# A change to a kernel

A Trainium2 kernel in raw Bass. Each change is traced through the code before it is run; then its result is given, and at the end why.

## The kernel

This version passes the check below. Parts that the changes do not touch are left out, as marked.

~~~python
from contextlib import ExitStack
import numpy as np
import concourse.bass as bass
from concourse import mybir
ALU = mybir.AluOpType
ACT = mybir.ActivationFunctionType
F32 = mybir.dt.float32
F32R = mybir.dt.float32r
BF16 = mybir.dt.bfloat16
U32 = mybir.dt.uint32
I32 = mybir.dt.int32
AX = mybir.AxisListType
P = 128
BATCH, SEQ = 16, 256
PAIR = 2
TOK = PAIR * SEQ
TILES = TOK // P
PASSES = BATCH // PAIR
HEADS, HD = 16, 8
GROUPS, QUAD = 4, 32
HPG = HEADS // GROUPS
V1 = HD + 1
V2 = 2 * V1
EXPERTS = 8
# ... lines 25 to 27 left out
MQH, MQD = 4, 32
MV1 = MQD + 1
BANKS = 4
# ... lines 31 to 38 left out
STAGES = {
# ... lines 40 to 53 left out
    "causal2": [("g", 1)] + HEADED,
    "mlp": [("g", 1), ("router", EXPERTS), ("up", FF0), ("down", FF0)],
    "arccos": [("q", P), ("k", P), ("v", P), ("o", P), ("bq", 1), ("bk", 1), ("bv", P), ("bo", 1)],
# ... lines 57 to 62 stand in the diff
        first, names = at, {}
        for name, width in parts:
            names[name] = (at, width)
# ... lines 66 to 68 left out
class Turn:
    def __init__(self, register, shift):
        self.register, self.shift = register, shift
    def count(self, per_pass, more):
        fixed = self.shift * per_pass + more
        return fixed if self.register is None else self.register * per_pass + fixed
class Signal:
    def __init__(self, sem, counts, ahead=0):
        self.sem, self.base, self.total, self.ahead = sem, {}, 0, ahead
        for stage in sorted(counts, key=ORDER.index):
            self.base[stage] = self.total
            self.total += counts[stage]
    def at(self, turn, stage, n=1):
        return turn.count(self.total, self.ahead + self.base[stage] + n)
    def before(self, turn):
        return turn.count(self.total, self.ahead)
ORDER = ["load", "causal0", "moe0", "causal1", "mqa", "moe1", "linear", "causal2", "mlp",
         "arccos", "qlora", "block0_in", "block0", "block1_in", "block1", "block2_in", "block2"]
CAUSAL = ("causal0", "causal1", "causal2")
# ... lines 88 to 106 stand in the diff
RESID = ["load", "causal0", "moe0", "causal1", "mqa", "moe1", "linear", "causal2", "mlp", "arccos",
         "block0_in", "block0", "block1_in", "block1", "block2_in", "block2"]
MROUNDS = PAIR * 3
MSETS = MROUNDS * 2
ESETS = PAIR * HPG
TRIOS = (3, 3, 2)
CSETS = GROUPS * len(TRIOS)
HEADW = SEQ + P
QSETS = PAIR * 2
UNITS = PAIR * 2
# ... lines 117 to 146 stand in the diff
    for half in halves:
        for _ in half:
            pass
# ... lines 150 to 183 stand in the diff
        self.wbc = self.qk
        self.v18 = sb("v18", [P, TILES, HEADS, V2])
        self.v9 = self.v18[:, :, :, 0:V1]
        if self.front:
            self.rden = sb("rden", [P, PAIR, 2 * MQH])
# ... lines 189 to 206 stand in the diff
        self.part_hi = scratch[:, 6 * TOK:7 * TOK]
        self.parts = {s: [parts[:, j * TOK:(j + 1) * TOK] for j in range(HPG)] for s in HEADED_STAGES}
        self.parts["arccos"] = [] if self.front else [self.y[:], self.z[:], self.sq[:], self.cen[:]]
# ... lines 210 to 216 left out
        self.gate = scratch[:, 5 * TOK:7 * TOK].rearrange("p (s t) -> p s t", s=2)
        self.lg, self.pr, self.t8, self.wtok = (sb(n, [P, TILES, EXPERTS]) for n in ("lg", "pr", "t8", "wtok"))
# ... lines 219 to 225 stand in the diff
        self.resid = signal("resid", {r: 1 for r in RESID}, ahead=1)
        self.norm_mean = signal("norm_mean", {n: 1 for n in centred})
# ... lines 228 to 238 left out
        self.q_ready = signal("q_ready", {s: 2 for s in HEADED_STAGES + ("arccos",)} | {"mqa": 1})
        self.k_ready = signal("k_ready", {s: 2 for s in HEADED_STAGES + ("arccos",)} | {"mqa": 1})
        self.v_ready = signal("v_ready", {s: 1 for s in ATTENTION})
        self.max_ps = signal("max_ps", {s: MSETS for s in CAUSAL} | {"mqa": 2 * TILES})
        self.max_done = signal("max_done", {s: MSETS for s in CAUSAL} | {"mqa": 2 * TILES})
        self.max_pair = signal("max_pair", {s: 1 for s in CAUSAL + ("mqa",)})
        self.negm_high = signal("negm_high", {s: 1 for s in CAUSAL + ("mqa",)})
        self.negm_ps = signal("negm_ps", {s: 1 for s in CAUSAL + ("mqa",)})
        self.negm_ready = signal("negm_ready", {s: 1 for s in CAUSAL + ("mqa",)})
        self.score_ps = signal("score_ps", {s: CSETS for s in CAUSAL} | {"linear": 2 * ESETS, "mqa": QSETS, "arccos": 2 * UNITS})
# ... lines 249 to 295 left out
        return self.z if stage in ("mqa", "causal2") else self.x
def build(nc, x_dram, w_dram, qw_dram, out_dram):
    cols, width = columns()
    with ExitStack() as ctx:
        def sb(name, shape, dt=F32):
            return ctx.enter_context(nc.sbuf_tensor(name, shape, dt))
        def sem(name):
# ... lines 303 to 336 stand in the diff
            src, _, centred, _, _, gain = NORMS[n]
            yield
            if centred:
                yield
                pe.wait_ge(*source(h, turn, n))
                nc.tensor.matmul(h.ps[:, centre_bank(n), :], C("centre"), h.buf[src][:], start=True, stop=True)\
                    .then_inc(h.norm_mean.sem, 1)
# ... lines 344 to 350 stand in the diff
            src, _, centred, eps, _, _ = NORMS[n]
            yield
# ... lines 353 to 356 left out
            else:
                yield
                act.wait_ge(*source(h, turn, n))
                nc.scalar.activation(h.sq[:], h.buf[src][:], ACT.Square).then_inc(h.norm_sq.sem, 1)
# ... lines 361 to 364 left out
            if n in TWICE:
                nc.scalar.activation(h.cen[:], h.ps[:, 1, :], ACT.Ln, scale=RMS_SCALE, bias=C("eps56")).then_inc(h.norm_ln.sem, 1)
                nc.scalar.activation(h.sq[:], h.ps[:, 1, :], ACT.Ln, bias=C(eps)).then_inc(h.norm_ln.sem, 1)
# ... lines 368 to 370 left out
            else:
                nc.scalar.activation(h.sq[:], h.ps[:, 1, :], ACT.Ln, bias=C(eps)).then_inc(h.norm_ln.sem, 1)
# ... lines 373 to 375 left out
        def norm_dve(dve, h, turn, n):
            src, dst, centred, _, _, gain = NORMS[n]
            yield
# ... lines 379 to 389 stand in the diff
                centred_x = h.ps[:, centre_bank(n), :]
                nc.vector.scalar_tensor_tensor(out=h.buf[dst][:], in0=centred_x, scalar=W(gain, "g"), in1=h.cen[:],
# ... lines 392 to 395 left out
            elif centred:
                nc.vector.tensor_tensor(h.buf[dst][:], h.ps[:, centre_bank(n), :], h.sq[:], ALU.mult).then_inc(h.norm_out.sem, 1)
# ... lines 398 to 403 stand in the diff
            for t in range(TILES):
                last = nc.tensor.matmul(h.ps[:, bank, t * n:(t + 1) * n], h.xn[:, t * P:(t + 1) * P], w,
                                        start=True, stop=True)
# ... lines 407 to 413 stand in the diff
                    pe.wait_ge(h.norm_out.sem, h.norm_out.at(turn, s, 2))
                last = nc.tensor.matmul(h.ps[:, g, :], W(s, "q")[:, g * P:(g + 1) * P], h.xn[:], start=True, stop=True)
# ... lines 416 to 428 left out
        def high_act(act, ps, high, sign, done):
            nc.scalar.activation(high.bitcast(F32R), ps, ACT.Copy, scale=C(sign)).then_inc(done.sem, 1)
# ... lines 431 to 433 left out
        def headed_project_act(act, h, turn, s):
            for i, (ps_sig, sign, high) in enumerate(((h.q_ps, "q_sign", h.q_high), (h.k_ps, "k_sign", h.k_high))):
                yield
                for c in range(2):
                    two = slice(2 * c, 2 * c + 2)
                    yield
                    act.wait_ge(ps_sig.sem, ps_sig.at(turn, s, c + 1))
                    if s == "linear":
                        nc.scalar.activation(h.rect[:, two, :], h.ps[:, two, :], ACT.Relu).then_inc(h.rect_ready.sem, 1)
# ... lines 443 to 450 left out
            nc.scalar.activation(h.v18[:].rearrange("p t h (c d) -> p (t h) c d", c=2)[:, :, :, 0:HD],
                                 values.unsqueeze(2).broadcast_to([P, TILES * HEADS, 2, HD]), ACT.Copy).then_inc(h.v_ready.sem, 1)
# ... lines 453 to 458 left out
        def split_queries_dve(dve, h, turn, s, src):
            for c in range(2):
                two = slice(2 * c, 2 * c + 2)
# ... lines 462 to 464 left out
        def split_keys_dve(dve, h, turn, s, src):
            for c in range(2):
                two = slice(2 * c, 2 * c + 2)
# ... lines 468 to 470 left out
        def mset(m):
            b, part, js = m // 6, m // 2 % 3, slice(2 * (m % 2), 2 * (m % 2) + 2)
# ... lines 473 to 507 left out
        def max_dve(dve, h, turn, s):
            for m in range(MSETS):
                yield
                b, qt, keys, g0, ng, js = mset(m)
                yield
                dve.wait_ge(h.max_ps.sem, h.max_ps.at(turn, s, m + 1))
                into = max_columns(h, slice(2 * b + qt, 2 * b + qt + 1), 0)[:, 0, js, g0:g0 + ng]
                nc.vector.tensor_reduce(into, h.ps[:, js, :].rearrange("p j (g k) -> p j g k", k=keys),
                                        AX.X, ALU.max, negate=True).then_inc(h.max_done.sem, 1)
            yield from max_end_dve(dve, h, turn, s, MSETS)
# ... lines 518 to 526 left out
        def trio(e):
            g, i = e // len(TRIOS), e % len(TRIOS)
            first = sum(TRIOS[:i])
# ... lines 530 to 606 left out
        def linear_pv_pe(pe, h, turn, s, e):
# ... lines 608 to 616 left out
            for g in range(GROUPS):
                hd = HPG * g + j
                out = h.ps[rows(g, V2), 3, b * SEQ:(b + 1) * SEQ]
                first, second = h.v18[:, 2 * b, hd, :], h.v18[:, 2 * b + 1, hd, :]
# ... lines 621 to 676 left out
        def heads_out_pe(pe, h, turn, s):
            yield
            pe.wait_ge(h.part_ready.sem, h.part_ready.at(turn, s, UNITS if s == "arccos" else HPG))
            for bank, pick, done in ((1, "den", h.den_ps), (0, "dense", h.yT_ps)):
                for j in range(HPG):
                    if s == "arccos":
                        part, chosen = h.parts[s][j], C(pick)[:, j * P:(j + 1) * P]
                    else:
                        part, chosen = h.split_parts[:, j * TOK:(j + 1) * TOK], picks[pick][:, j * P:(j + 1) * P]
                    last = nc.tensor.matmul(h.ps[:, bank, :], chosen, part, start=(j == 0), stop=(j == HPG - 1))
                last.then_inc(done.sem, 1)
            yield
            pe.wait_ge(h.yT_ready.sem, h.yT_ready.at(turn, s))
            nc.tensor.matmul(h.ps[:, 1, :], W(s, "o"), h.xn[:], start=True, stop=True).then_inc(h.o_ps.sem, 1)
        def heads_out_act(act, h, turn, s):
# ... lines 692 to 696 left out
            if s == "linear":
                nc.scalar.activation(recip, h.ps[:, 1, :], ACT.Ln, bias=C("lin_eps")).then_inc(h.den_ln.sem, 1)
# ... lines 699 to 703 left out
        def heads_out_dve(dve, h, turn, s):
# ... lines 705 to 707 left out
            nc.vector.tensor_tensor(h.xn[:], h.ps[:, 0, :], h.recip[s], ALU.mult).then_inc(h.yT_ready.sem, 1)
            yield from residual_dve(dve, h, turn, s)
        def residual_dve(dve, h, turn, s):
# ... lines 711 to 713 left out
            if s == "arccos":
                nc.vector.scalar_tensor_tensor(out=r[:], in0=h.ps[:, 1, :], scalar=W(s, "bo"), in1=r[:],
                                               op0=ALU.add, op1=ALU.add).then_inc(h.resid.sem, 1)
            else:
                nc.vector.tensor_tensor(r[:], r[:], h.ps[:, 1, :], ALU.add).then_inc(h.resid.sem, 1)
# ... lines 719 to 761 left out
        def mqa_out_pe(pe, h, turn, s):
# ... lines 763 to 769 left out
            nc.tensor.matmul(h.ps[:, 1, :], W(s, "o"), h.xn[:], start=True, stop=True).then_inc(h.o_ps.sem, 1)
        def mqa_out_act(act, h, turn, s):
            yield
            act.wait_ge(h.yT_ps.sem, h.yT_ps.at(turn, s))
# ... lines 774 to 780 stand in the diff
            values_pe(h, 2, W(s, "v"), MQD)
            for m in range(TILES):
# ... lines 783 to 857 left out
        def mqa_dve(dve, h, turn, s):
# ... lines 859 to 871 left out
                yield
                yield from mqa_norm_dve(dve, h, turn, s, b)
# ... lines 874 to 880 stand in the diff
            values_pe(h, 2, W(s, "v"), P)
            yield
            for i, (bank, square) in enumerate(((3, h.sq), (0, h.cen))):
                yield
                pe.wait_ge(h.arc_sq.sem, h.arc_sq.at(turn, s, i + 1))
                nc.tensor.matmul(h.ps[:, bank, :], C("blk8"), square[:], start=True, stop=True).then_inc(h.arc_norm_ps.sem, 1)
# ... lines 887 to 938 left out
        def arccos_act(act, h, turn, s):
# ... lines 940 to 956 left out
            for i, (sign, high) in enumerate((("q_sign", h.q_high), ("k_sign", h.k_high))):
                yield
                for c in range(2):
                    two = slice(2 * c, 2 * c + 2)
# ... lines 961 to 965 left out
            for u in range(UNITS):
                cosines = h.cosines[:, u % 2, :]
# ... lines 968 to 980 left out
        def arccos_sums_dve(dve, h, turn, s, u):
            yield
            dve.wait_ge(h.arc_pass.sem, h.arc_pass.at(turn, s, ARC_STEPS * (u + 1)))
            for kt in range(2):
                nc.vector.tensor_reduce(
                    h.nsum[:, kt, :].rearrange("p (g2 j) -> p j g2", g2=2),
                    h.cosines[:, u % 2, kt * 4 * TOK:(kt + 1) * 4 * TOK].rearrange("p (j g2 q) -> p j g2 q", g2=2, q=SEQ),
                    AX.X, ALU.add).then_inc(h.nsum_step.sem, 1)
# ... lines 989 to 999 left out
        def arccos_dve(dve, h, turn, s):
            yield
            dve.wait_ge(h.v_ps.sem, h.v_ps.at(turn, s))
            nc.vector.tensor_tensor(h.v9[:, :, :, 0:HD].rearrange("p t h d -> p (t h) d"),
                                    h.ps[:, 2, :].rearrange("p (h d) -> p h d", d=HD),
                                    W(s, "bv").unsqueeze(1).broadcast_to([P, TILES, P])
                                    .rearrange("p t (h d) -> p t h d", d=HD), ALU.add).then_inc(h.v_ready.sem, 1)
# ... lines 1007 to 1039 left out
                if 0 < u <= UNITS:
                    yield
            yield from heads_out_dve(dve, h, turn, s)
# ... lines 1043 to 1049 stand in the diff
            last.then_inc(h.logits_ps.sem, 1)
            if s == "moe0":
                yield
# ... lines 1053 to 1075 left out
        def router_act(act, h, turn, s):
# ... lines 1077 to 1091 left out
            else:
                yield
                act.wait_ge(h.wbc_ps.sem, h.wbc_ps.at(turn, s))
                nc.scalar.activation(h.wbc[:, 0:BANKS, :], h.ps[:], ACT.Copy).then_inc(h.wbc_ready.sem, 1)
        def router_dve(dve, h, turn, s):
            n = 0
            def step(ins, then_max=False):
# ... lines 1099 to 1102 left out
                if then_max:
                    dve.sem_inc(wait_carrier)
# ... lines 1105 to 1126 left out
            first, second = t8[:, :, 0:1], t8[:, :, 1:2]
# ... lines 1128 to 1166 left out
        def moe0_pe(pe, h, turn, s):
            yield from router_pe(pe, h, turn, s)
            w1, w2 = W(s, "w1"), W(s, "w2")
            for f in range(FSETS + 1):
# ... lines 1171 to 1181 left out
                if f > 0:
                    e, part = (f - 1) // 2, (f - 1) % 2
# ... lines 1184 to 1204 left out
        def moe0_dve(dve, h, turn, s):
            yield from router_dve(dve, h, turn, s)
            for e in range(EXPERTS):
# ... lines 1208 to 1214 left out
                nc.vector.scalar_tensor_tensor(out=h.tmp, in0=h.ps[:, 2 + e % 2, :], scalar=W(s, "b2")[:, e:e + 1],
                                               in1=h.wbc[:, e, :], op0=ALU.add, op1=ALU.mult).then_inc(h.ffn_taken.sem, 1)
# ... lines 1217 to 1219 left out
                nc.vector.tensor_tensor(h.x[:], h.x[:], h.tmp, ALU.add).then_inc(done.sem, 1)
# ... lines 1221 to 1249 left out
        def moe1_dve(dve, h, turn, s):
            yield from router_dve(dve, h, turn, s)
            for e in range(EXPERTS + 2):
# ... lines 1253 to 1262 left out
                if e > 0:
# ... lines 1264 to 1273 left out
                    yield
                    dve.wait_ge(h.ffn_taken.sem, h.ffn_taken.at(turn, s, f + 1))
# ... lines 1276 to 1283 stand in the diff
                yield
                if f > 0:
# ... lines 1286 to 1308 left out
        def mlp_dve(dve, h, turn, s):
# ... lines 1310 to 1316 left out
            nc.vector.tensor_tensor(h.z[:], h.z[:], h.tmp, ALU.add).then_inc(h.ffn_added.sem, 1)
            yield
            dve.wait_ge(h.ffn_added.sem, h.ffn_added.at(turn, s))
            nc.vector.tensor_tensor(h.x[:], h.x[:], h.z[:], ALU.add).then_inc(h.resid.sem, 1)
        def block_pe(pe, h, turn, s):
            i = int(s[-1])
            yield
            if i == 0:
                yield
                pe.wait_ge(h.norm_out.sem, h.norm_out.at(turn, "qlora"))
            else:
                pe.wait_ge(h.resid.sem, h.resid.at(turn, f"block{i - 1}"))
# ... lines 1329 to 1335 left out
        def block_act(act, h, turn, s):
# ... lines 1337 to 1342 left out
            nc.scalar.activation(h.sq[:], h.xn[:], ACT.Gelu, scale=W("qlora", "gamma")[:, i:i + 1],
                                 bias=W("qlora", "beta")[:, i:i + 1]).then_inc(h.gelu_ready.sem, 1)
        def block_dve(dve, h, turn, s):
# ... lines 1346 to 1349 left out
            nc.vector.tensor_scalar(h.y[:], h.ps[:, 2, :], bias[:, 2 * i:2 * i + 1], None, ALU.add).then_inc(h.resid.sem, 1)
# ... lines 1351 to 1354 left out
            nc.vector.scalar_tensor_tensor(out=out[:], in0=h.ps[:, 3, :], scalar=bias[:, 2 * i + 1:2 * i + 2],
                                           in1=h.z[:], op0=ALU.add, op1=ALU.add).then_inc(done.sem, 1)
            if i == 2:
                yield
                dve.wait_ge(h.lin_sum.sem, h.lin_sum.at(turn, s))
                nc.vector.tensor_tensor(h.z[:], h.x[:], h.y[:], ALU.add).then_inc(h.resid.sem, 1)
# ... lines 1361 to 1364 left out
            in_table[0] = name
        def run(eng, runs, stage_of, before_back=None):
# ... lines 1367 to 1431 stand in the diff
            pe.wait_ge(consts_ready, CONSTS)
            run(pe, PE_RUNS, {"norm": norm_pe, "causal": headed_pe, "linear": headed_pe, "mqa": mqa_pe, "moe0": moe0_pe,
                     "moe1": moe1_pe, "mlp": mlp_pe, "arccos": arccos_pe, "block": block_pe}, lora_pe)
        @block.scalar
        def _(act):
            act.wait_ge(loaded["const"], 16)
            act.wait_ge(consts_ready, CONSTS)
            run(act, ACT_RUNS, {"norm": norm_act, "causal": headed_act, "linear": headed_act, "mqa": mqa_act, "moe0": moe0_act,
# ... lines 1440 to 1446 stand in the diff
            dve.wait_ge(loaded["lora"], 16)
# ... lines 1448 to 1454 stand in the diff
            dve.wait_ge(loaded["const"], 16)
            dve.wait_ge(loaded["masks"], 16)
            nc.vector.tensor_copy(ident_bf[:], C("ident")).then_inc(consts_ready, 1)
            nc.vector.tensor_copy(mask_q[:], W("masks", "mask_q")).then_inc(consts_ready, 1)
            nc.vector.tensor_copy(before_bf[:], W("masks", "before")).then_inc(consts_ready, 1)
            nc.vector.tensor_copy(max_rows[:], C("max_rows")).then_inc(consts_ready, 1)
# ... lines 1461 to 1468 stand in the diff
    p = np.arange(P)
    head, dim = p // HD, p % HD
# ... lines 1471 to 1473 left out
    den = np.zeros((P, HPG, P), np.float32)
    for first in (0, V1):
        den[QUAD * (head // HPG) + first + HD, head % HPG, p] = 1.0
    dense = np.zeros((P, HPG, P), np.float32)
    for first in (0, V1):
# ... lines 1479 to 1487 left out
    return {"ident": np.eye(P, dtype=np.float32), "blk8": (head[:, None] == head[None, :]).astype(np.float32),
# ... lines 1489 to 1494 left out
            "iota": np.tile(np.arange(EXPERTS, dtype=np.float32), (P, 1)), "eps5": col(1e-5), "eps6": col(1e-6), "eps56": col(1e-11),
            "half": col(0.5), "one": col(1.0), "ln1024": col(np.log(1024.0)), "lin_eps": col(LIN_EPS), "den": den.reshape(P, -1), "dense": dense.reshape(P, -1)}
def _quadrants(w, rows_first):
    heads = w.reshape(P, HPG, GROUPS, HD).transpose(0, 2, 1, 3) if rows_first else w.reshape(P, GROUPS, HPG, HD)
    return np.tile(heads[:, :, :, None, :], (1, 1, 1, QUAD // HD, 1)).reshape(P, GROUPS * P)
# ... lines 1500 to 1506 left out
def kernel(**inputs):
# ... lines 1508 to 1516 left out
    both = {n: np.concatenate([a[f"L1_ffn_e{n}"], a[f"L1_ffn_s{n}"][None]], 0) for n in ("W1", "W2", "W3")}
    parts = {
# ... lines 1519 to 1524 left out
        "mqa": {"g": a["L1_ffn_g1"][:, None], "q": a["L1_ffn_Wq"].T, "k": np.tile(a["L1_ffn_Wkc"].T, (1, MQH)),
# ... lines 1526 to 1545 left out
    args.append(nc.dram_tensor("out_dram", (P, BATCH * SEQ), F32, kind="ExternalOutput").ap())
# ... lines 1547 to 1550 left out
~~~

## The check

Each version is built for the chip and then run in the instruction-level simulator with its race detector on. The run must end, and the outputs must be finite and agree with the reference within bounds. A version can fail by a data race, a semaphore race, a deadlock, NaN or inf, wrong values, a read of memory that it has not written, or a refusal by the build. The simulator fills memory that was never written with NaN and refuses most reads of bytes that still belong to an earlier tile. The race detector takes semaphore waits and drains, with what follows from them, as order. Queue order serves between TensorE's matmuls and transposes, except in the row-tile case below; on another engine it does not order a compute instruction's write after an earlier compute instruction's read, whatever the distance. It also counts as data races, when nothing orders them, two engines on one PSUM bank and 32-partition quadrant, reads included; two matmuls from different row tiles of one tiling mode into one bank and quadrant; and two Pool instructions in which different Q7 cores both read or both write the same 16 partitions, the cores being counted from each operand's start partition. A wait on an engine's compute instruction covers its earlier compute instructions. Most reads of SBUF or PSUM bytes last written under another tensor's name are refused, padding included.

## Change 1, to the kernel above

~~~diff
--- before.py
+++ after.py
@@ -57,6 +57,8 @@
     "qlora": [("bias", 6), ("gamma", 3), ("beta", 3)],
 }
 ONCE = ("masks", "lora")
+LOADS = {"const": ("const",), "masks": ("masks",), "first": ("causal0",), "moe0": ("moe0",), "front": ("causal1", "mqa", "moe1"),
+         "lora": ("lora",), "back": ("qlora", "linear"), "late": ("causal2", "mlp", "arccos")}
 def columns():
     out, at = {}, 0
     for stage, parts in STAGES.items():
@@ -88,19 +90,19 @@
 HEADED_STAGES = ("causal0", "causal1", "linear", "causal2")
 ATTENTION = HEADED_STAGES + ("mqa", "arccos")
 NORMS = {
-    "causal0": ("x", "xn", True, "eps5", ("resid", "load"), None),
-    "moe0": ("x", "xn", True, "eps5", ("resid", "causal0"), None),
-    "causal1": ("x", "xn", True, "eps5", ("resid", "moe0"), None),
-    "mqa": ("x", "xn", True, "eps5", ("resid", "causal1"), "mqa"),
-    "moe1": ("z", "xn", False, "eps6", ("resid", "mqa"), "moe1"),
-    "linear": ("x", "xn", True, "eps5", ("handed", "moe1"), None),
-    "causal2": ("x", "xn", True, "eps5", ("resid", "linear"), "causal2"),
-    "mlp": ("z", "xn", False, "eps6", ("resid", "causal2"), "mlp"),
-    "arccos": ("x", "xn", True, "eps5", ("resid", "mlp"), None),
-    "qlora": ("x", "z", True, "eps5", ("resid", "arccos"), None),
-    "block0": ("y", "xn", True, "eps5", ("resid", "block0_in"), None),
-    "block1": ("y", "xn", True, "eps5", ("resid", "block1_in"), None),
-    "block2": ("y", "xn", True, "eps5", ("resid", "block2_in"), None),
+    "causal0": ("x", "xn", True, "eps5", "load", None),
+    "moe0": ("x", "xn", True, "eps5", "causal0", None),
+    "causal1": ("x", "xn", True, "eps5", "moe0", None),
+    "mqa": ("x", "xn", True, "eps5", "causal1", "mqa"),
+    "moe1": ("z", "xn", False, "eps6", "mqa", "moe1"),
+    "linear": ("x", "xn", True, "eps5", "load", None),
+    "causal2": ("x", "xn", True, "eps5", "linear", "causal2"),
+    "mlp": ("z", "xn", False, "eps6", "causal2", "mlp"),
+    "arccos": ("x", "xn", True, "eps5", "mlp", None),
+    "qlora": ("x", "z", True, "eps5", "arccos", None),
+    "block0": ("y", "xn", True, "eps5", "block0_in", None),
+    "block1": ("y", "xn", True, "eps5", "block1_in", None),
+    "block2": ("y", "xn", True, "eps5", "block2_in", None),
 }
 TWICE = ("mqa", "causal2")
 RMS_SCALE = 1.0 + 1e-6
@@ -117,30 +119,19 @@
 UHEADS = HEADS // 2
 ARC_STEPS = 6
 FSETS = EXPERTS * 2
-PE_RUNS = (
-    1, 2, 1, 1, 1, 2, 2, 2, 2, 1, 2, 2, 2, 10, 1, 8, 1, 8, 1, 3, 3, 1, 2, 2, 2, 3, 2, 2, 1, 1, 1, 1, 1, 2, 2, 2,
-    1, 1, 1, 1, 1, 1, 1, 1, 1, 1, 1, 2, 2, 2, 1, 3, 2, 1, 2, 2, 1, 2, 1, 2, 1, 2, 1, 2, 2, 2, 1, 2, 1, 2, 2, 2,
-    1, 1, 1, 4, 1, 2, 2, 3, 1, 1, 2, 2, 2, 3, 1, 4, 1, 1, 1, 1, 2, 3, 1, 1, 2, 1, 1, 1, 2, 2, 1, 2, 2, 2, 1, 14,
-    3, 1, 2, 1, 2, 2, 1, 1, 1, 2, 2, 2, 1, 1, 1, 1, 4, 1, 2, 2, 2, 1, 1, 1, 5, 3, 2, 1, 1, 1, 4, 1, 70,
-)
-ACT_RUNS = (
-    1, 3, 2, 3, 3, 5, 3, 4, 2, 1, 1, 22, 2, 3, 2, 1, 2, 2, 14, 2, 2, 2, 2, 2, 1, 2, 2, 5, 2, 5, 2, 2, 3, 5, 2,
-    2, 3, 2, 1, 7, 2, 4, 7, 5, 4, 3, 4, 2, 4, 3, 4, 7, 5, 3, 3, 3, 4, 3, 12, 28, 15, 3, 2, 2, 3, 3, 4, 2, 1, 3,
-    1, 9, 2, 2, 2, 3, 2, 1, 72,
-)
-DVE_RUNS = (
-    1, 1, 1, 2, 2, 3, 3, 2, 3, 1, 4, 4, 2, 3, 2, 4, 4, 1, 4, 1, 4, 3, 4, 3, 2, 12, 2, 18, 2, 2, 2, 4, 4, 2, 3,
-    1, 2, 1, 1, 3, 2, 3, 2, 4, 2, 4, 2, 7, 2, 3, 1, 1, 1, 1, 1, 2, 1, 26, 2, 2, 3, 2, 2, 1, 1, 2, 5, 1, 4, 1, 4,
-    2, 10, 1, 5, 1, 1, 2, 2, 3, 74,
-)
+REGION = 67392
+PE_RUNS = {"fronts": (), "both": (), "backs": ()}
+ACT_RUNS = {"fronts": (), "both": (), "backs": ()}
+DVE_RUNS = {"fronts": (), "both": (), "backs": ()}
 FRONT = [("norm", "causal0"), ("causal", "causal0"), ("norm", "moe0"), ("moe0", "moe0"), ("norm", "causal1"),
          ("causal", "causal1"), ("norm", "mqa"), ("mqa", "mqa"), ("norm", "moe1"), ("moe1", "moe1")]
 BACK = [("norm", "linear"), ("linear", "linear"), ("norm", "causal2"), ("causal", "causal2"),
         ("norm", "mlp"), ("mlp", "mlp"), ("norm", "arccos"), ("arccos", "arccos"), ("norm", "qlora"),
         ("block", "block0"), ("block", "block1"), ("block", "block2")]
 def weave(runs, halves):
-    for half in halves:
-        next(half)
+    if runs:
+        for half in halves:
+            next(half)
     for i, steps in enumerate(runs):
         for _ in range(steps):
             next(halves[i % 2], None)
@@ -150,34 +141,48 @@
 def in_turn(parts, turn, stage_of):
     for kind, name in parts:
         yield from stage_of[kind](turn, name)
+class Region:
+    def __init__(self, nc, ctx, name, size):
+        self.nc, self.ctx, self.name, self.size = nc, ctx, name, size
+        ctx.enter_context(nc.sbuf_tensor(f"{name}_region", [P, size // 4], F32))
+        self.base = nc.sbuf_base - size
+        self.ps = ctx.enter_context(nc.psum_tensor(f"{name}_ps", [P, BANKS, 512], F32))
+        self.sems, self.spent = {}, {}
+    def sem(self, sig):
+        if sig not in self.sems:
+            self.sems[sig] = self.ctx.enter_context(self.nc.semaphore(f"{self.name}_{sig}"))
+        return self.sems[sig]
 class Half:
-    def __init__(self, nc, ctx, name, parts):
-        stages = {n for _, n in parts} | {f"block{i}_in" for i in range(3)} | {"load"}
-        self.front = parts is FRONT
+    def __init__(self, region, name, parts, passes):
+        nc = region.nc
+        stages = {n for _, n in parts} | {"load"}
+        self.front, self.region, self.passes = parts is FRONT, region, passes
         if not self.front:
-            stages -= {"load"}
-        else:
-            stages -= {f"block{i}_in" for i in range(3)}
+            stages |= {f"block{i}_in" for i in range(3)}
         norms = [n for kind, n in parts if kind == "norm"] + [n for kind, n in parts if kind == "block"]
-        def sb(buf, shape, dt=F32):
-            return ctx.enter_context(nc.sbuf_tensor(f"{name}_{buf}", shape, dt))
+        def sb(buf, shape, dt=F32, size=4):
+            out = nc.alloc_sbuf_tensor_at(f"{name}_{buf}", shape, dt, offset=region.base + used[0])
+            used[1] = used[0]
+            used[0] += -(-size * int(np.prod(shape[1:])) // 32) * 32
+            assert used[0] <= region.size
+            return out
         def rounded(buf, shape, first=0):
-            return nc.alloc_sbuf_tensor_at(f"{name}_{buf}", shape, F32R, offset=last_at[0] + 4 * first)
-        def at_last(buf, shape):
-            out = sb(buf, shape)
-            last_at[0] = nc.sbuf_base - 4 * int(np.prod(shape[1:]))
-            return out
-        last_at = [0]
+            return nc.alloc_sbuf_tensor_at(f"{name}_{buf}", shape, F32R, offset=region.base + used[1] + 4 * first)
+        used = [0, 0]
         def signal(sig, counts, ahead=0):
             mine = {s: n for s, n in counts.items() if s in stages}
-            return Signal(ctx.enter_context(nc.semaphore(f"{name}_{sig}")), mine, ahead) if mine else None
-        self.ps = ctx.enter_context(nc.psum_tensor(f"{name}_ps", [P, BANKS, 512], F32))
+            if not mine:
+                return None
+            out = Signal(region.sem(sig), mine, region.spent.get(sig, ahead))
+            region.spent[sig] = out.ahead + passes * out.total
+            return out
+        self.ps = region.ps
         self.x = sb("x", [P, TOK])
         self.z = sb("z", [P, TOK])
         self.xn = sb("xn", [P, TOK])
         self.cen = sb("cen", [P, TOK])
         self.sq = sb("sq", [P, TOK])
-        self.qk = at_last("qk", [P, 2 * GROUPS, TOK])
+        self.qk = sb("qk", [P, 2 * GROUPS, TOK])
         qkr = rounded("qkr", [P, 2 * GROUPS, TOK])
         self.q4, self.k4 = self.qk[:, 0:GROUPS, :], self.qk[:, GROUPS:, :]
         self.q4r, self.k4r = qkr[:, 0:GROUPS, :], qkr[:, GROUPS:, :]
@@ -189,18 +194,17 @@
             self.v33 = sb("v33", [P, TILES, MV1])
             self.xin = sb("xin", [P, TOK])
             scratch = sb("scratch", [P, 7 * TOK])
-            parts = at_last("parts", [P, HPG * TOK])
+            parts = sb("parts", [P, HPG * TOK])
             self.split_parts = rounded("split_parts", [P, HPG * TOK])
             self.negm, self.maxTr = sb("negm", [P, TILES, P]), sb("maxTr", [P, TOK], F32R)
             self.ytok = scratch[:, 6 * TOK:7 * TOK].rearrange("p (t c) -> p t c", t=TILES)
         else:
             self.vs = sb("vs", [P, 2, UHEADS, V1])
             self.nsum = sb("nsum", [P, 2, UHEADS])
-            scratch = at_last("cosines", [P, 2 * 2 * UHEADS * SEQ])
+            scratch = sb("cosines", [P, 2 * 2 * UHEADS * SEQ])
             self.cosines = scratch[:, :].rearrange("p (u c) -> p u c", u=2)
             self.maxTr = rounded("maxTr", [P, TOK], 13 * TOK)
             self.split_parts = rounded("split_parts", [P, HPG * TOK], 8 * TOK)
-            self.scratch = scratch
             parts = scratch[:, 8 * TOK:12 * TOK]
             self.negm = scratch[:, 12 * TOK:13 * TOK].rearrange("p (t c) -> p t c", t=TILES)
             self.y = sb("y", [P, TOK])
@@ -219,7 +223,7 @@
         if self.front:
             self.ixf, self.oh1, self.oh2, self.ohs = (sb(n, [P, TILES, EXPERTS]) for n in ("ixf", "oh1", "oh2", "ohs"))
             self.ix = sb("ix", [P, TILES, EXPERTS], U32)
-            self.ohs_bf = sb("ohs_bf", [P, TILES, EXPERTS], BF16)
+            self.ohs_bf = sb("ohs_bf", [P, TILES, EXPERTS], BF16, 2)
         self.s1, self.s2, self.s3, self.s4 = (sb(n, [P, TILES, 1]) for n in ("s1", "s2", "s3", "s4"))
         self.buf = {"x": self.x, "z": self.z, "xn": self.xn, "y": None if self.front else self.y}
         centred = [n for n in norms if NORMS[n][2]]
@@ -303,34 +307,47 @@
             return ctx.enter_context(nc.semaphore(name))
         skip = cols["const"][0]
         wts = sb("wts", [P, width - skip])
+        wts_base = nc.sbuf_base - 4 * (width - skip)
+        picks = {}
+        for n in ("den", "dense"):
+            first = cols["const"][2][n][0] - skip
+            picks[n] = nc.alloc_sbuf_tensor_at(f"picks_{n}", [P, HPG * P], F32R, offset=wts_base + 4 * first)
         weff = sb("weff", [P, 6 * P])
+        weff_int = nc.alloc_sbuf_tensor_at("weff_int", [P, 6 * P], I32, offset=nc.sbuf_base - 4 * 6 * P)
         ident_bf, mask_q, before_bf, ones_bf = (
             sb(n, [P, P], BF16) for n in ("ident_bf", "mask_q", "before_bf", "ones_bf"))
-        zero_bf = sb("zero_bf", [P, 1], BF16)
+        zero_bf, spare = sb("zero_bf", [P, 1], BF16), sb("spare", [P, 1])
         max_rows = sb("max_rows", [P, GROUPS], F32R)
-        picks = {n: sb(f"picks_{n}", [P, HPG * P], F32R) for n in ("den", "dense")}
-        front, back = Half(nc, ctx, "front", FRONT), Half(nc, ctx, "back", BACK)
-        once = back.scratch[:, 0:skip]
-        qint = back.scratch[:, skip:skip + 6 * P].bitcast(I32)
+        handed = [sb(f"handed{i}", [P, TOK]) for i in range(2)]
+        one, two = Region(nc, ctx, "one", REGION), Region(nc, ctx, "two", REGION)
+        one_front, two_front = Half(one, "front", FRONT, PASSES - 1), Half(two, "front2", FRONT, 1)
+        two_back, one_back = Half(two, "back", BACK, PASSES - 1), Half(one, "back2", BACK, 1)
+        def once_at(s):
+            first = cols["arccos" if s == "masks" else "causal2"][0] - skip
+            return wts[:, first:first + cols[s][1] - cols[s][0]]
         def W(stage, name):
             at, n = cols[stage][2][name]
-            return once[:, at:at + n] if stage in ONCE else wts[:, at - skip:at - skip + n]
+            if stage in ONCE:
+                return once_at(stage)[:, at - cols[stage][0]:at - cols[stage][0] + n]
+            return wts[:, at - skip:at - skip + n]
         def C(name):
             return W("const", name)
-        loaded = {s: sem(f"loaded_{s}") for s in STAGES}
+        loaded = {g: sem(f"loaded_{g}") for g in LOADS}
+        group = {s: g for g, stages in LOADS.items() for s in stages}
         qint_loaded = sem("qint_loaded")
         consts_ready = sem("consts_ready")
         wait_carrier = sem("wait_carrier")
         dequant_step = sem("dequant_step")
         lora_ps = sem("lora_ps")
         weff_ready = sem("weff_ready")
-        xin_loaded = sem("xin_loaded")
+        xin_loaded = {one_front: sem("xin_loaded"), two_front: sem("xin2_loaded")}
+        moved = sem("moved")
         out_stored = sem("out_stored")
+        def weights_of(s):
+            return loaded[group[s]], 16 * len(LOADS[group[s]])
         block = ctx.enter_context(nc.Block())
         def source(h, turn, n):
-            kind, after = NORMS[n][4]
-            sig = {"resid": h.resid, "handed": front.resid}[kind]
-            return sig.sem, sig.at(turn, after)
+            return h.resid.sem, h.resid.at(turn, NORMS[n][4])
         def centre_bank(n):
             return 3 if n in TWICE else 0
         def norm_pe(pe, h, turn, n):
@@ -344,7 +361,7 @@
             yield
             if gain:
                 yield
-                pe.wait_ge(loaded[gain], 16)
+                pe.wait_ge(*weights_of(gain))
             pe.wait_ge(h.norm_sq.sem, h.norm_sq.at(turn, n))
             nc.tensor.matmul(h.ps[:, 1, :], C("mean"), h.sq[:], start=True, stop=True).then_inc(h.norm_var.sem, 1)
         def norm_act(act, h, turn, n):
@@ -379,11 +396,13 @@
             if n == "causal0":
                 yield
                 dve.wait_ge(h.resid.sem, h.resid.before(turn))
-                dve.wait_ge(xin_loaded, turn.count(16, 16))
+                dve.wait_ge(xin_loaded[h], turn.count(16, 16))
                 nc.vector.tensor_copy(h.x[:], h.xin[:]).then_inc(h.resid.sem, 1)
-            if n == "causal2":
+            if n == "causal2" and h is two_back:
                 yield
                 dve.wait_ge(out_stored, turn.count(16, 16))
+            if n == "linear":
+                yield from take_over_dve(dve, h, turn)
             yield
             dve.wait_ge(h.norm_rstd.sem, h.norm_rstd.at(turn, n))
             if n in TWICE:
@@ -398,6 +417,21 @@
             else:
                 nc.vector.scalar_tensor_tensor(out=h.buf[dst][:], in0=h.buf[src][:], scalar=W(gain, "g"), in1=h.sq[:],
                                                op0=ALU.mult, op1=ALU.mult).then_inc(h.norm_out.sem, 1)
+        def take_over_dve(dve, h, turn):
+            yield
+            dve.wait_ge(h.resid.sem, h.resid.before(turn))
+            dve.wait_ge(two_front.resid.sem, two_front.resid.at(Turn(None, 0), "moe1"))
+            if h is one_back:
+                dve.wait_ge(one_front.resid.sem, one_front.resid.at(Turn(None, PASSES - 2), "moe1"))
+                nc.vector.tensor_copy(h.x[:], handed[1][:]).then_inc(h.resid.sem, 1)
+                return
+            dve.wait_ge(one_front.resid.sem, one_front.resid.at(turn, "moe1"))
+            dve.wait_ge(moved, turn.count(1, 1))
+            nc.vector.tensor_copy(h.x[:], handed[0][:]).then_inc(h.resid.sem, 1)
+            if turn.register is not None:
+                yield
+                dve.wait_ge(h.resid.sem, h.resid.at(turn, "load"))
+                nc.vector.tensor_copy(handed[0][:], handed[1][:]).then_inc(moved, 1)
         def rows(j, n):
             return slice(QUAD * j, QUAD * j + n)
         def values_pe(h, bank, w, n):
@@ -407,7 +441,7 @@
             last.then_inc(h.v_ps.sem, 1)
         def headed_project_pe(pe, h, turn, s):
             yield
-            pe.wait_ge(loaded[s], 16)
+            pe.wait_ge(*weights_of(s))
             pe.wait_ge(h.norm_out.sem, h.norm_out.at(turn, s))
             for g in range(GROUPS):
                 if g == centre_bank(s) and s in TWICE:
@@ -774,7 +808,7 @@
             nc.scalar.activation(h.xn[:], h.ps[:, 0, :], ACT.Copy).then_inc(h.yT_ready.sem, 1)
         def mqa_pe(pe, h, turn, s):
             yield
-            pe.wait_ge(loaded[s], 16)
+            pe.wait_ge(*weights_of(s))
             pe.wait_ge(h.norm_out.sem, h.norm_out.at(turn, s))
             nc.tensor.matmul(h.ps[:, 0, :], W(s, "q"), h.xn[:], start=True, stop=True).then_inc(h.q_ps.sem, 1)
             nc.tensor.matmul(h.ps[:, 1, :], W(s, "k"), h.xn[:], start=True, stop=True).then_inc(h.k_ps.sem, 1)
@@ -874,7 +908,7 @@
             yield from residual_dve(dve, h, turn, s)
         def arccos_pe(pe, h, turn, s):
             yield
-            pe.wait_ge(loaded[s], 16)
+            pe.wait_ge(*weights_of(s))
             pe.wait_ge(h.norm_out.sem, h.norm_out.at(turn, s))
             nc.tensor.matmul(h.ps[:, 0, :], W(s, "q"), h.xn[:], start=True, stop=True).then_inc(h.q_ps.sem, 1)
             nc.tensor.matmul(h.ps[:, 1, :], W(s, "k"), h.xn[:], start=True, stop=True).then_inc(h.k_ps.sem, 1)
@@ -1043,7 +1077,7 @@
         def router_pe(pe, h, turn, s):
             yield
             pe.wait_ge(h.norm_out.sem, h.norm_out.at(turn, s))
-            pe.wait_ge(loaded[s], 16)
+            pe.wait_ge(*weights_of(s))
             for t in range(TILES):
                 last = nc.tensor.matmul(h.ps[:, 0, t * EXPERTS:(t + 1) * EXPERTS], h.xn[:, t * P:(t + 1) * P],
                                         W(s, "router"), start=True, stop=True)
@@ -1276,8 +1310,10 @@
                     nc.vector.tensor_tensor(h.z[:], h.z[:], h.tmp, ALU.add).then_inc(h.ffn_added.sem, 1)
             yield
             dve.wait_ge(h.ffn_added.sem, h.ffn_added.at(turn, s, EXPERTS + 1))
-            dve.wait_ge(back.resid.sem, back.resid.before(turn))
-            nc.vector.tensor_tensor(back.x[:], h.x[:], h.z[:], ALU.add).then_inc(h.resid.sem, 1)
+            into = handed[0] if h is one_front and turn.register is None else handed[1]
+            if turn.register is not None:
+                dve.wait_ge(moved, turn.count(1, 1))
+            nc.vector.tensor_tensor(into[:], h.x[:], h.z[:], ALU.add).then_inc(h.resid.sem, 1)
         def mlp_pe(pe, h, turn, s):
             yield from router_pe(pe, h, turn, s)
             for f in range(3):
@@ -1367,65 +1403,70 @@
             def half(h, parts, turn):
                 return in_turn(parts, turn, {kind: lambda t, s, f=f: f(eng, h, t, s) for kind, f in stage_of.items()})
             table(None)
-            weave((), [half(front, FRONT, Turn(None, 0))])
+            weave(runs["fronts"], [half(one_front, FRONT, Turn(None, 0)), half(two_front, FRONT, Turn(None, 0))])
             table(None)
             if before_back:
                 before_back(eng)
-            with eng.Fori(0, PASSES - 1) as i:
-                weave(runs, [half(front, FRONT, Turn(i, 1)), half(back, BACK, Turn(i, 0))])
+            with eng.Fori(0, PASSES - 2) as i:
+                weave(runs["both"], [half(one_front, FRONT, Turn(i, 1)), half(two_back, BACK, Turn(i, 0))])
             table(None)
-            weave((), [half(back, BACK, Turn(None, PASSES - 1))])
+            weave(runs["backs"], [half(two_back, BACK, Turn(None, PASSES - 2)), half(one_back, BACK, Turn(None, 0))])
         @block.sync
         def _(sp):
             def load(s):
                 first, end, _ = cols[s]
-                into = once[:, first:end] if s in ONCE else wts[:, first - skip:end - skip]
-                sp.dma_start(into, w_dram[:, first:end]).then_inc(loaded[s], 16)
+                into = once_at(s) if s in ONCE else wts[:, first - skip:end - skip]
+                sp.dma_start(into, w_dram[:, first:end]).then_inc(loaded[group[s]], 16)
             def load_x(p, tokens):
                 if not isinstance(p, Turn):
                     p = Turn(None, p)
-                sp.wait_ge(front.resid.sem, front.resid.at(p, "load"))
+                sp.wait_ge(one_front.resid.sem, one_front.resid.at(p, "load"))
                 sp.sem_inc(wait_carrier)
-                sp.dma_start(front.xin[:], x_dram[:, tokens]).then_inc(xin_loaded, 16)
-            def store(p, tokens):
-                sp.wait_ge(back.resid.sem, back.resid.at(p, "block2"))
+                sp.dma_start(one_front.xin[:], x_dram[:, tokens]).then_inc(xin_loaded[one_front], 16)
+            def store(h, p, tokens):
+                sp.wait_ge(h.resid.sem, h.resid.at(p, "block2"))
                 sp.sem_inc(wait_carrier)
-                sp.dma_start(out_dram[:, tokens], back.z[:]).then_inc(out_stored, 16)
+                sp.dma_start(out_dram[:, tokens], h.z[:]).then_inc(out_stored, 16)
             load("const")
             load("masks")
-            sp.dma_start(front.xin[:], x_dram[:, 0:TOK]).then_inc(xin_loaded, 16)
+            sp.dma_start(one_front.xin[:], x_dram[:, 0:TOK]).then_inc(xin_loaded[one_front], 16)
+            sp.dma_start(two_front.xin[:], x_dram[:, TOK:2 * TOK]).then_inc(xin_loaded[two_front], 16)
             for s in ("causal0", "moe0", "causal1", "mqa", "moe1"):
                 load(s)
-            load_x(0, slice(TOK, 2 * TOK))
+            load_x(0, slice(2 * TOK, 3 * TOK))
             load("lora")
-            sp.dma_start(qint, qw_dram).then_inc(qint_loaded, 16)
-            for s in ("qlora", "linear", "causal2", "mlp", "arccos"):
+            sp.dma_start(weff_int[:], qw_dram).then_inc(qint_loaded, 16)
+            for s in ("qlora", "linear"):
                 load(s)
-            with sp.Fori(0, PASSES - 2) as i:
-                load_x(Turn(i, 1), bass.ds(i * TOK + 2 * TOK, TOK))
-                store(Turn(i, 0), bass.ds(i * TOK, TOK))
-            for p in range(PASSES - 2, PASSES):
-                store(Turn(None, p), slice(p * TOK, (p + 1) * TOK))
+            sp.wait_ge(weff_ready, 1)
+            sp.sem_inc(wait_carrier)
+            for s in ("causal2", "mlp", "arccos"):
+                load(s)
+            with sp.Fori(0, PASSES - 3) as i:
+                load_x(Turn(i, 1), bass.ds(i * TOK + 3 * TOK, TOK))
+                store(two_back, Turn(i, 0), bass.ds(i * TOK, TOK))
+            for p in range(PASSES - 3, PASSES - 1):
+                store(two_back, Turn(None, p), slice(p * TOK, (p + 1) * TOK))
+            store(one_back, Turn(None, 0), slice((PASSES - 1) * TOK, PASSES * TOK))
             sp.wait_ge(out_stored, (PASSES + 1) * 16)
         @block.gpsimd
         def _(pool):
-            nc.gpsimd.memset(front.v18[:], 1.0).then_inc(consts_ready, 1)
-            nc.gpsimd.memset(back.v18[:], 1.0).then_inc(consts_ready, 1)
+            for h in (one_front, two_front):
+                nc.gpsimd.memset(h.v18[:], 1.0).then_inc(consts_ready, 1)
+                nc.gpsimd.memset(h.negm[:], 0.0).then_inc(consts_ready, 1)
+                nc.gpsimd.memset(h.v33[:], 1.0).then_inc(consts_ready, 1)
             nc.gpsimd.memset(zero_bf[:], 0.0).then_inc(consts_ready, 1)
-            nc.gpsimd.memset(front.negm[:], 0.0).then_inc(consts_ready, 1)
-            nc.gpsimd.memset(back.negm, 0.0).then_inc(consts_ready, 1)
-            nc.gpsimd.memset(front.v33[:], 1.0).then_inc(consts_ready, 1)
-            nc.gpsimd.memset(back.z[:], 0.0).then_inc(out_stored, 16)
-        CONSTS = 13
+            nc.gpsimd.memset(spare[:], 0.0).then_inc(out_stored, 16)
+        CONSTS = 14
         def lora_pe(pe):
             pe.wait_ge(loaded["lora"], 16)
             for i in range(6):
-                last = nc.tensor.matmul(back.ps[:, i // 4, i % 4 * P:(i % 4 + 1) * P],
+                last = nc.tensor.matmul(two_back.ps[:, i // 4, i % 4 * P:(i % 4 + 1) * P],
                                         W("lora", "la")[0:RANK, i * P:(i + 1) * P],
                                         W("lora", "lb")[0:RANK, i * P:(i + 1) * P], start=True, stop=True)
             last.then_inc(lora_ps, 1)
             pe.wait_ge(weff_ready, 1)
-            pe.wait_ge(loaded["qlora"], 16)
+            pe.wait_ge(*weights_of("qlora"))
         @block.tensor
         def _(pe):
             pe.wait_ge(loaded["const"], 16)
@@ -1440,7 +1481,7 @@
                       "moe1": moe1_act, "mlp": mlp_act, "arccos": arccos_act, "block": block_act})
         def dequant_dve(dve):
             dve.wait_ge(qint_loaded, 16)
-            nc.vector.tensor_copy(weff[:], qint).then_inc(dequant_step, 1)
+            nc.vector.tensor_copy(weff[:], weff_int[:]).then_inc(dequant_step, 1)
             dve.wait_ge(dequant_step, 1)
             nc.vector.tensor_scalar(weff[:], weff[:], 1.0 / 7.5, -1.0, ALU.mult, ALU.add).then_inc(dequant_step, 1)
             dve.wait_ge(dequant_step, 2)
@@ -1448,7 +1489,7 @@
             nc.vector.tensor_tensor(weff[:], weff[:], W("lora", "scale"), ALU.mult).then_inc(dequant_step, 1)
             dve.wait_ge(dequant_step, 3)
             dve.wait_ge(lora_ps, 1)
-            nc.vector.tensor_tensor(weff[:], weff[:], back.ps[:, 0:2, :].rearrange("p a b -> p (a b)")[:, 0:6 * P], ALU.add)\
+            nc.vector.tensor_tensor(weff[:], weff[:], two_back.ps[:, 0:2, :].rearrange("p a b -> p (a b)")[:, 0:6 * P], ALU.add)\
                 .then_inc(weff_ready, 1)
         @block.vector
         def _(dve):
@@ -1461,8 +1502,9 @@
             nc.vector.tensor_copy(ones_bf[:], W("masks", "ones")).then_inc(consts_ready, 1)
             for name in picks:
                 nc.vector.tensor_copy(picks[name][:], C(name)).then_inc(consts_ready, 1)
-            nc.vector.memset(front.x[:], 0.0).then_inc(front.resid.sem, 1)
-            nc.vector.memset(back.x[:], 0.0).then_inc(back.resid.sem, 1)
+            for h in (one_front, two_front):
+                nc.vector.memset(h.x[:], 0.0).then_inc(h.resid.sem, 1)
+            nc.vector.memset(handed[1][:], 0.0).then_inc(moved, 1)
             run(dve, DVE_RUNS, {"norm": norm_dve, "causal": headed_dve, "linear": headed_dve, "mqa": mqa_dve, "moe0": moe0_dve,
                       "moe1": moe1_dve, "mlp": mlp_dve, "arccos": arccos_dve, "block": block_dve}, dequant_dve)
 def _constants():
~~~

### Trace

1. The diff, in order.
- `LOADS` groups stages onto shared load semaphores. `NORMS` entries lose the "handed" source, and `linear` now waits on `load`.
- `PE_RUNS`, `ACT_RUNS` and `DVE_RUNS` become dictionaries with every entry `()`. `weave` primes the halves only if `runs` is non-empty.
- `Region` owns SBUF, four PSUM banks and semaphores. `Half` lays its buffers in a region at fixed offsets, and two halves share each region.
- `picks` becomes an F32R alias over `wts`. `weff_int` aliases `weff`. `handed[0..1]` and `spare` are new. `masks` and `lora` sit in the columns of later stages.
- `take_over_dve` is new, with semaphore `moved`. The last add of `moe1_dve` writes `handed`.
- The loop runs `PASSES - 2` trips, with two fronts before it and two backs after it. The SP, Pool and dequant streams follow.

2. Constants. Pool adds 3 for each of two halves plus `zero_bf`, 7 in all. The DVE does ident, mask_q, before, max_rows, ones and two picks, 7. The sum is 14, equal to `CONSTS = 14`. The old sum was 6 + 7 = 13, also equal.

3. Load semaphores. `weights_of(s)` returns `16 * len(LOADS[group])`: 48 for "front", 32 for "back", 48 for "late". The Trainium skill's DMA page warns that intermediate values on a semaphore shared by DMAs in flight prove nothing about one DMA. Each wait here is for the full sum of its group, so it closes.

4. Do the late loads overwrite masks or lora while they are read? SP waits `sp.wait_ge(weff_ready, 1)` before `causal2`, `mlp` and `arccos`. `weff_ready` comes from the last dequant add, which waits `lora_ps` and follows the DVE mask copies. Those printed reads are covered.

5. Pass counts. `one_front` has 1 + 6 = 7 turns, `two_front` 1, `two_back` 6 + 1 = 7 and `one_back` 1. `region.spent[sig] = out.ahead + passes * out.total` starts each second half where the first ends. `two_back.resid.before` at turn 0 is 1 plus the `two_front` total, which is right.

6. `out_stored`. The Pool memset gives 16 and eight stores give 128, so the last wait of 144 is met. `two_back` turn k waits 16k + 16, which is the memset plus the k earlier stores. Store k is issued only after block2 of turn k, so no later increment can fill that wait.

7. The meaning of `handed`. The prologue writes pass 0 to `handed[0]` through `into = handed[0] if h is one_front and turn.register is None`, and pass 1 to `handed[1]`. Trip i of the back copies `handed[0]` and moves `handed[1]` to `handed[0]`. The front then has to refill `handed[1]` with pass i + 2. The last two backs take passes 6 and 7. The data plan is sound if the move precedes the refill.

8. Is the move issued before the wait for it? The waiting line in the front is `if turn.register is not None: dve.wait_ge(moved, turn.count(1, 1))` in `moe1_dve`. The front turn is `Turn(i, 1)`, so `fixed = 1 * 1 + 1 = 2` and the target is i + 2. On trip 0 it is 2, on trip 3 it is 5, and on the last trip (5) it is 7.
The increments of `moved` are the memset of `handed[1]`, giving 1, and the move in `take_over_dve`, `.then_inc(moved, 1)`, once per trip. On entry to trip 0 the value is 1. Reaching 2 needs the move of trip 0 itself.

9. Where does the DVE queue hold that move? The loop body is `weave(runs["both"], [half(one_front, FRONT, Turn(i, 1)), half(two_back, BACK, Turn(i, 0))])`, with `DVE_RUNS["both"]` equal to `()`. In `weave` the priming is skipped and `for i, steps in enumerate(runs)` has no trips. What remains is `for half in halves: for _ in half: pass`. It exhausts the whole front generator first and then the back generator.
So the DVE stream of trip 0 is all of `one_front` from causal0 to moe1, then linear with `take_over_dve`. The wait for `moved >= 2` stands ahead of the only instruction that can raise it, on the same engine.

10. Could another engine raise `moved`? The printed increments are only the vector memset and the vector copy inside `take_over_dve`. The copy in the prologue's `two_front` does not exist, because `take_over_dve` runs only for `n == "linear"`. The sequencer cannot pass its own wait, and the Trainium skill describes the VectorE queue as strict FIFO. A previous trip cannot help, since trip 0 has none.

11. Does the front reach that wait, or does an earlier wait stop it? In the prologue both fronts have `register` None, so neither waits on `moved`. The `xin_loaded` target for `Turn(i, 1)` is 16i + 32: 32 on trip 0. `load_x(0, ...)` supplies it after the prologue's `load` increment. `two_front` waits 16 on its own semaphore. The printed waits of the front read signals of its own region, whose producers also run the front first with empty runs. Nothing printed stops it earlier.

12. Check against the old form. The old `moe1_dve` waited `back.resid.before(turn)` with the same `Turn(i, 1)`, a value reached only after pass i of the back. It lived on non-empty runs that put the DVE work of the back ahead of the front's last add. The empty runs remove that interleaving while `moved` keeps the same kind of dependence on the back half.

13. Other places: `picks`. The DVE writes the den and dense bytes as `picks_den` and `picks_dense`, yet `heads_out_pe` in arccos reads `C(pick)`, which is `wts`. Those bytes were last written under another name, so the read would be refused. It sits in the arccos stage of the back.

14. `v18`. Front and back place it at the same offset, after x, z, xn, cen, sq and qk. The ones columns are set only by memsets through `one_front` and `two_front`. In the linear stage the ACT copy writes only `0:HD` of each 9, while `linear_pv_pe` takes `h.v18[:, 2 * b, hd, :]` with all 18 columns. The ninth column was last written under the front's name, so this too would be refused, again only in the back half.

15. `lora_pe` now writes banks 0 and 1 of the region that `two_front` used. The PE waits on the last readers of those banks in moe1 are in left-out lines, so no race is claimed. A space sum cannot be formed, since FF0 and the other widths are not printed.

16. Ranking. The back's first `linear` work on PE waits for `h.resid` at `load`, which `take_over_dve` produces behind the blocked DVE wait. The faults of steps 13 and 14 are therefore never reached. The stuck wait in trip 0, `moved >= 2` with the value 1, holds on every schedule and is met first. The forecast is a hang.

Verdict before the run: it deadlocks (chance of passing: 2 in 100).

### Result

The version deadlocked.

~~~text
DeadlockException: Deadlock detected!
simulate(): machine quiescent with 12 timeline(s) still parked — deadlock:
  Core 0: DVE waits for an instruction of its own.
  The program has branches, so an instruction said to be still to come may never run.
  Core 0: DVE is stuck at I-10357 (TensorTensor, kernel.py:1316): moved (Sem252) is 1 and must be >= 2. DVE I-10372 (TensorCopy, kernel.py:434) would add 1, but comes 6 instructions after this wait, on the same engine.
  Core 0: PL is stuck at I-11394 (EventSemaphore, just after kernel.py:1459): barrier_Pool_Activation_PE_DVE_SP_gather (Sem96) is 0 and must be >= 4. SP I-11391 (Drain, just after kernel.py:1429) would add 1, but comes 12 instructions after I-203, where SP is stuck; 3 more instructions would add to it.
  Core 0: PE is stuck at I-3919 (Matmult, kernel.py:359): two_resid (Sem151) is 7 and must be >= 8. DVE I-10368 (TensorCopy, kernel.py:430) would add 1, but comes 4 instructions after I-10357, where DVE is stuck; 21 more instructions would add to it.
  Core 0: SP is stuck at I-203 (EventSemaphore, just before kernel.py:1429): two_resi
~~~

## Trying a fix

Steps 8 and 9 found it: DVE waits at I-10357 for `moved` >= 2 while I-10372 stands behind it. The loop must trace the back first; empty runs then suffice. Steps 13 to 15 are mended too, with the dropped zeroing of the back's `negm`. The message is cut at SP.

~~~diff
--- before.py
+++ after.py
@@ -422,4 +422,6 @@
             dve.wait_ge(h.resid.sem, h.resid.before(turn))
             dve.wait_ge(two_front.resid.sem, two_front.resid.at(Turn(None, 0), "moe1"))
+            nc.vector.memset(h.v18[:], 1.0)
+            nc.vector.memset(h.negm, 0.0)
             if h is one_back:
                 dve.wait_ge(one_front.resid.sem, one_front.resid.at(Turn(None, PASSES - 2), "moe1"))
@@ -715,5 +717,5 @@
                 for j in range(HPG):
                     if s == "arccos":
-                        part, chosen = h.parts[s][j], C(pick)[:, j * P:(j + 1) * P]
+                        part, chosen = h.parts[s][j], picks[pick][:, j * P:(j + 1) * P].bitcast(F32)
                     else:
                         part, chosen = h.split_parts[:, j * TOK:(j + 1) * TOK], picks[pick][:, j * P:(j + 1) * P]
@@ -1409,5 +1411,5 @@
                 before_back(eng)
             with eng.Fori(0, PASSES - 2) as i:
-                weave(runs["both"], [half(one_front, FRONT, Turn(i, 1)), half(two_back, BACK, Turn(i, 0))])
+                weave(runs["both"], [half(two_back, BACK, Turn(i, 0)), half(one_front, FRONT, Turn(i, 1))])
             table(None)
             weave(runs["backs"], [half(two_back, BACK, Turn(None, PASSES - 2)), half(one_back, BACK, Turn(None, 0))])
@@ -1461,4 +1463,5 @@
         def lora_pe(pe):
             pe.wait_ge(loaded["lora"], 16)
+            pe.wait_ge(two_front.resid.sem, two_front.resid.at(Turn(None, 0), "moe1"))
             for i in range(6):
                 last = nc.tensor.matmul(two_back.ps[:, i // 4, i % 4 * P:(i % 4 + 1) * P],
~~~

In trip i the move now raises `moved` to i + 2 before the front waits for it; SP's order of loads and stores still closes. The memsets follow `h.resid.before(turn)`, after the previous user of the region, and later DVE signals cover them. The den and dense values are 0 and 1, so the bitcast loses nothing. The risk that weighs most is another reuse across halves in left-out lines. Chance of passing: 70 in 100.

The patched version passed the check.

The run confirms that issuing the back first removes the deadlock; it cures the fault in the simulator (the patched version was not run on a chip). No run tested the `v18`, `negm`, bitcast or `lora_pe` hunks alone. The `negm` memset and the wait in `lora_pe` rest on left-out lines. So does the claim that the `dense` values are 0 and 1: the printed lines show it for `den` alone. Tracing the back first is not the only way: run lists that put the move ahead of the front's wait could serve too. That wait adds order, both memsets repeat every pass, and empty runs still weave nothing.

## Why change 1 failed

The rule that decides the case is that an engine cannot pass its own wait, so an increment that the wait needs and only the same engine issues has to come first in its stream. The message reports the wrong order, and the printed `weave` shows where it comes from. The passing kernel had a similar wait, `back.resid.before(turn)`, which its non-empty `DVE_RUNS` kept satisfiable.

A chip would be harmed too (not run): each engine has one instruction stream, and the Trainium skill lists unsatisfiable semaphore waits as a cause of hangs.

The trace in hindsight. The forecast of a hang was right, and steps 8 to 10, which decided it, hold. Step 16's claim that PE's `linear` work is blocked is confirmed by the message. Step 11 is inexact where it says that the front's printed waits read signals of its own region: PE also waits on load semaphores through `weights_of`. SP issues the front's loads before its first wait, so the step's conclusion stands.

The reads in steps 13 and 14 were never reached in the failing version, so no run shows their refusal. The patched version has neither: arccos reads `picks[pick]`, and the back writes the ones of `v18` under its own name. The trace missed that the change drops the memset of `back.negm`, which the patched version restores in `take_over_dve`. How `negm` is read stands in left-out lines.

Step 15 left the reuse of banks 0 and 1 by `lora_pe` open. The patched version adds a wait there, so its pass does not show whether the reuse was a race without it. The pass does show that the space suffices.

To carry over. When a change lets one half of a woven loop wait on a semaphore that the other half raises on the same engine, expand the weave for trip 0 with the actual run lists. Check that the increments which the wait needs are issued before it.
